# A change to a kernel

A Trainium2 kernel in raw Bass. Each change is traced through the code before it is run; then its result is given, and at the end why.

## The inputs

The reference program's inputs, by name, type and shape:

~~~text
L0_attn_X: float32 [2, 1024, 256]
L0_attn_ln_g: float32 [256]
L0_attn_ln_b: float32 [256]
L0_attn_Wq: float32 [256, 256]
L0_attn_bq: float32 [256]
L0_attn_Wk: float32 [256, 256]
L0_attn_bk: float32 [256]
L0_attn_Wv: float32 [256, 256]
L0_attn_bv: float32 [256]
L0_attn_Wo: float32 [256, 256]
L0_attn_bo: float32 [256]
L0_ffn_U: float32 [8, 256, 64]
L0_ffn_V: float32 [8, 64, 256]
L0_ffn_W1: float32 [256, 256]
L0_ffn_b1: float32 [256]
L0_ffn_W2: float32 [256, 8]
L0_ffn_b2: float32 [8]
~~~

## The kernel

This version passes the check below. Parts that the changes do not touch are left out, as marked.

~~~python
from contextlib import ExitStack
import concourse.bass as bass
from concourse import mybir
ALU = mybir.AluOpType
ACT = mybir.ActivationFunctionType
AX = mybir.AxisListType
F32 = mybir.dt.float32
F32R = mybir.dt.float32r
BF16 = mybir.dt.bfloat16
I32 = mybir.dt.int32
P = 128
HEADS = 16
DH = 16
HPG = 4
GROUPS = HEADS // HPG
VW = 32
CHUNK = 512
TPC = CHUNK // P
LN_EPS = 1e-5
MASKED = -1e30
RSQRT_MAGIC = float(0x5F3759DF)
DVE_RING, ACT_RING = 4, 3
PROBS = 3
ROWS = 3 * DH
HALF = P // 2
def max_units(chunk):
    units = []
    for t in range(chunk * TPC, (chunk + 1) * TPC):
        for k0 in range(0, (t + 1) * P, CHUNK):
            w = min(CHUNK, (t + 1) * P - k0)
            n = 2 if w <= 2 * P else 1
            units += [(t, k0, w, m, n, k0 + w == (t + 1) * P) for m in range(0, 2, n)]
    return units
def first_query(c, kt):
    return max(kt * P, c * CHUNK)
def block_of(n, chunks):
    return n // (chunks * GROUPS), n // GROUPS % chunks, n % GROUPS
def paced(items, k0, k1):
    total, at, out = sum(w for w, _ in items), 0, []
    for w, ev in items:
        out.append((k0 + (k1 - k0) * (at + w / 2) / total, ev))
        at += w
    return out
def project(b, c, ks):
    return [(0.4, ("xt", b, c, k)) for k in ks]
def finish(b, c, ks):
    ts = range(c * TPC, (c + 1) * TPC, 2)
    return ([(0.7, ("norm", b, c, k)) for k in ks] + [(1.7, ("r1", b, t)) for t in ts]
            + [(0.7, ("ln", 2, b, c, part)) for part in range(4)] + [(0.5, ("x1t", b, c, k)) for k in ks]
            + [(1.7, ("h", b, c, k)) for k in ks] + [(0.9, ("lg", b, c)), (0.1, ("weigh", b, c)), (0.9, ("alpha", b, c))])
def mixture(b, c):
    ts = range(c * TPC, (c + 1) * TPC)
    out = []
    for t in range(ts[0], ts[-1] + 3):
        out += [(1.7, ("vx", b, t))] * (t in ts) + [(0.5, ("avt", b, t - 1))] * (t - 1 in ts) + [(1.7, ("u", b, t - 2))] * (t - 2 in ts)
    out += [(0.5, ("ln", 3, b, c, 0)), (0.9, ("ln", 3, b, c, 1))]
    for i in range(2):
        out += [(0.5, ("ln", 3, b, c, 2 + i)), (0.0, ("store", b, c, i))]
    return out
def program_order(batches, chunks, parts):
    ks = range(parts)
    blocks = batches * chunks * GROUPS
    units = [max_units(c) for c in range(chunks)]
    todo = [(n, u) for n in range(blocks) for u in range(len(units[block_of(n, chunks)[1]]))]
    track = [(n, kt) for n in range(blocks) for kt in range(TPC * (block_of(n, chunks)[1] + 1))]
    begins = [track.index((n, 0)) for n in range(blocks)]
    last_kt = [TPC * (block_of(n, chunks)[1] + 1) - 1 for n in range(blocks)]
    needed = [sum(1 for m, _ in todo if m <= n) for n in range(blocks)]
    half = begins[chunks * GROUPS]
    qk1 = [(1.7, ("qk", 1, m, c, 1)) for c in range(chunks) for m in ks] + [(1.7, ("qk", 1, m, 0, 0)) for m in ks]
    ln1 = [(1.0, ("ln", 1, 1, c, part)) for c in range(chunks) for part in range(4)]
    side = paced([(1.7, ("v", 0, t)) for t in (4, 6)], 0, 2) + paced(ln1, 0.5, 5)
    side += paced([e for c in range(chunks) for e in project(1, c, ks)], 4, 6) + paced(qk1, 6, 16)
    side += paced([(1.7, ("qk", 1, m, 1, 0)) for m in ks], 17, 20)
    side += [(begins[GROUPS] + 12.0, ("load", 1, 0)), (begins[GROUPS] + 14.0, ("bo", 1, 0))]
    side += paced(finish(0, 0, ks), begins[GROUPS] + 3.5, begins[GROUPS] + 16) + paced(mixture(0, 0), begins[GROUPS] + 16, half + 0.5)
    side += paced([(1.7, ("v", 1, t)) for t in (0, 2, 4, 6)], half + 0.05, half + 5)
    side += paced(finish(0, 1, ks), half + 3.5, half + 13) + paced(mixture(0, 1), half + 13, half + 25)
    side += [(half + 14.0, ("load", 1, 1)), (half + 16.0, ("bo", 1, 1))]
    side += paced(finish(1, 0, ks), half + 25, half + 34) + paced(mixture(1, 0), half + 34, half + 47.5)
    side.sort(key=lambda e: e[0])
    order = [("load", 0, 0), ("weights", 0), ("load", 0, 1)]
    order += [("ln", 1, 0, c, part) for c in range(chunks) for part in range(4)]
# ... lines 84 to 88 left out
    def issue_max(upto):
        nonlocal issued
        while issued < min(upto, len(todo)):
            n, u = todo[issued]
            order.append(("max", n, u))
            issued += 1
            if issued in needed:
                order.append(("split", needed.index(issued)))
                due.append((issued + 2, needed.index(issued)))
            while due and issued >= due[0][0]:
                order.append(("rows", due.pop(0)[1]))
    def rows_upto(n):
        while due and due[0][1] <= n:
            order.append(("rows", due.pop(0)[1]))
    course = [(0, needed[0] + 3)] + [(begins[n] - 3.5, needed[n] + 2) for n in range(2, blocks)] + [(len(track), len(todo))]
    def target(k):
        for (k0, n0), (k1, n1) in zip(course, course[1:]):
            if k < k1:
                return n0 + (n1 - n0) * (k - k0) / (k1 - k0)
        return len(todo)
# ... lines 109 to 113 left out
                issue_max(issued + 1)
        order += [("kload", 0, g, c) for g in range(GROUPS)]
    order.append(("early", 1))
    for k in range(len(track) + 3):
        for m in range(2):
            if k < len(track):
                n, kt = track[k]
# ... lines 121 to 130 left out
            issue_max(int(target(k + (m + 1) / 2)))
            if 2 <= k < len(track) + 2 and m == 0 and track[k - 2][1] == last_kt[track[k - 2][0]]:
                order += [("drain", track[k - 2][0]), ("spread", track[k - 2][0])]
            while side and side[0][0] < k + (m + 1) / 2:
                order.append(side.pop(0)[1])
        if 0 < k <= len(track):
            order.append(("value", *track[k - 1]))
    order += [e for _, e in finish(1, chunks - 1, ks)] + [e for _, e in mixture(1, chunks - 1)]
    return order
def block_kernel(nc, x, vecs, rows, wq, wk, wv, wo, w1, w2, vt, ut, out):
    NB, S, D = x.shape
    T = S // P
    C = S // CHUNK
    KC = D // P
    E = w2.shape[1]
    ER = vt.shape[1]
    RC = ER // P
    G = GROUPS
    units = [max_units(c) for c in range(C)]
    order = program_order(NB, C, KC)
    x_v = x.rearrange("b (t p) d -> b p t d", p=P)
    out_v = out.rearrange("b (t p) d -> b p t d", p=P)
    with ExitStack() as ctx:
        def sb(name, shape, dt=F32):
            return ctx.enter_context(nc.sbuf_tensor(name, shape, dt))
        def sem(name):
            return ctx.enter_context(nc.semaphore(name))
# ... lines 158 to 164 left out
        cols = sb("cols", [P, 5, KC])
        flat = sb("flat", [P, 2 * D + E])
        ident = sb("ident", [P, P])
        ident_b = sb("ident_b", [P, P], BF16)
        mask = sb("mask", [P, P], BF16)
        x_in = sb("x_in", [P, T, D])
        x1 = sb("x1", [P, T, D])
        xt = sb("xt", [P, C, KC, CHUNK])
        qk = sb("qk", [P, 2, 2, C, KC, CHUNK])
        va = sb("va", [P, T, HEADS, DH, 2])
        stq = [sb(f"stq{g}", [P, 2, CHUNK], F32R) for g in range(G)]
        stk = [sb(f"stk{g}", [P, C, 2, CHUNK], F32R) for g in range(G)]
        pr = [sb(f"pr{i}", [P, HPG, CHUNK]) for i in range(PROBS)]
        mx = sb("mx", [P, 2, C, 2, 2, TPC])
        mhl = sb("mhl", [P, 2, 2, 2, 2, TPC], F32R)
        mrow = sb("mrow", [4 * HPG * 2, 2, P], F32R)
        av_raw = sb("av_raw", [P, 2, CHUNK])
        o_t = sb("o_t", [P, KC, 2, CHUNK])
        st6 = sb("st6", [P, 3, TPC, 6])
        mv = sb("mv", [P, 3, TPC, 2])
        nv = sb("nv", [P, 4, TPC])
        rstd = sb("rstd", [P, 3, TPC])
        lg = sb("lg", [P, C, TPC, E])
        le = sb("le", [P, C, TPC, E])
        sm = sb("sm", [P, C, TPC])
        alpha = sb("alpha", [P, C, TPC, E])
# ... lines 191 to 194 left out
        ps = ctx.enter_context(nc.psum_tensor("ps", [P, 8, CHUNK], F32))
# ... lines 196 to 198 left out
        s_w = {n: sem(f"s_w_{n}") for n in ("qk", "v", "o", "1", "2", "vt", "ut")}
# ... lines 200 to 203 left out
        s_stack_init = sem("s_stack_init")
        s_ones = sem("s_ones")
# ... lines 206 to 210 left out
        s_dve_full = sem("s_dve_full")
        s_dve_free = sem("s_dve_free")
        s_high = sem("s_high")
        s_stk = [[sem(f"s_stk{g}_{c}") for c in range(C)] for g in range(G)]
        s_stq = [sem(f"s_stq{g}") for g in range(G)]
        s_split = sem("s_split")
        s_rows = [sem(f"s_rows{i}") for i in range(2)]
        s_causal = sem("s_causal")
        s_value = sem("s_value")
        s_drain = sem("s_drain")
        s_spread = [sem(f"s_spread{i}") for i in range(2)]
        s_norm = sem("s_norm")
        s_x1 = sem("s_x1_done")
        s_logits = sem("s_logits")
        s_weighed = sem("s_weighed")
        s_y = sem("s_y")
        s_out = [sem(f"s_out{c}") for c in range(C)]
        def count(*kinds):
            return {ev: n + 1 for n, ev in enumerate(e for e in order if e[0] in kinds)}
        def count_ln(w):
            return {ev: n + 1 for n, ev in enumerate(e for e in order if e[0] == "ln" and e[1] == w and e[4] >= 2)}
        n_act = count("xt", "score", "x1t", "h", "avt")
        n_dve = count("qk", "v", "max", "rows", "r1", "lg", "vx", "u")
        n_high = count("qk")
        n_ln1, n_ln2, n_ln3 = count_ln(1), count_ln(2), count_ln(3)
        n_weigh, n_logits = count("weigh"), count("lg")
        n_split = count("split")
        n_value, n_norm = count("value"), count("norm")
        LOADS = 16 * 4
        def place(n):
            return block_of(n, C)
        def last_kt(c):
            return TPC * (c + 1) - 1
        def on_diagonal(n, kt):
            return kt >= place(n)[1] * TPC
        n_causal = {ev: n + 1 for n, ev in enumerate(e for e in order if e[0] == "value" and on_diagonal(*e[1:]))}
        dve_at, dve_before = {}, {}
        filled, at = [0] * DVE_RING, 0
        for ev in n_dve:
# ... lines 250 to 255 left out
        def act_bank(ev):
            return ps[:, DVE_RING + (n_act[ev] - 1) % ACT_RING, :]
        def dve_bank(ev):
            return ps[:, dve_at[ev], :]
        def dve_pair(ev):
            return ps[:, dve_at[ev]:dve_at[ev] + 2, :]
        def strip(i, n=ROWS):
            return slice(i * HALF, i * HALF + n)
        def probs(n, kt):
            return pr[(n_value["value", n, kt] - 1) % PROBS]
        def tile(t):
            return slice(t * P, (t + 1) * P)
        def normed(b, t):
            return x1[:, t, :] if b else pr[t // TPC][:, t % TPC // 2, t % 2 * D:(t % 2 + 1) * D]
        block = ctx.enter_context(nc.Block())
        @block.sync
        def _(sp):
            def weight(dst, src, name):
                sp.dma_start(dst, src.rearrange("(k p) n -> p k n", p=P)).then_inc(s_w[name], 16)
            for ev in order:
                kind, b = ev[:2]
# ... lines 277 to 289 left out
                if kind == "early":
                    for c in range(C):
                        sp.dma_start(x1[:, c * TPC:(c + 1) * TPC, :], x_v[b, :, c * TPC:(c + 1) * TPC, :]).then_inc(s_early[c], 16)
                    weight(w_o[:], wo, "o")
                    weight(w_1[:], w1, "1")
# ... lines 295 to 297 left out
                if kind in ("kload", "qload"):
                    _, _, g, c = ev
                    w = 1 if kind == "kload" else 0
                    sp.wait_ge(s_dve_free, n_dve["qk", b, KC - 1, c, w])
                    if kind == "kload" and b == 0 and c == 0:
                        sp.wait_ge(s_stack_init, g + 1)
                    if kind == "kload" and b:
                        sp.wait_ge(s_act_full, n_act["score", ((b - 1) * C + C - 1) * G + g, last_kt(C - 1), 1, 1])
                    if kind == "qload" and b + c:
                        n = (b * C + c - 1) * G + g
                        sp.wait_ge(s_act_full, n_act["score", n, last_kt(place(n)[1]), 1, 1])
                    done = s_stk[g][c] if kind == "kload" else s_stq[g]
                    to = stk[g][:, c] if kind == "kload" else stq[g]
                    for i in range(2):
                        head = slice((2 * g + i) * DH, (2 * g + i + 1) * DH)
                        both, one = strip(i, 2 * DH), slice(i * HALF + 2 * DH, i * HALF + ROWS)
                        if kind == "kload":
                            first, second = qk[head, 1, :, c], qk[head, 1, 0, c]
                        else:
                            high = qk[head, 0, 0, c].rearrange("p m s -> p (m s)").unsqueeze(1)
                            first, second = high.to_broadcast([DH, 2, KC * CHUNK]), qk[head, 0, 1, c]
                        sp.dma_start(to[both].bitcast(F32), first).then_inc(done, 16)
                        sp.dma_start(to[one].bitcast(F32), second).then_inc(done, 16)
                if kind == "rows":
                    n = ev[1]
                    g = place(n)[2]
                    sp.wait_ge(s_dve_free, n_dve[ev])
                    for i in range(2):
                        sp.dma_start(stq[g][i * HALF + ROWS:i * HALF + ROWS + 2].bitcast(F32),
                                     mrow[i * 4 * TPC:(i + 1) * 4 * TPC, n % 2, :].bitcast(F32)).then_inc(s_rows[n % 2], 16)
                if kind == "spread":
                    n = ev[1]
                    b, c, g = place(n)
                    sp.wait_ge(s_drain, n + 1)
                    if b + c:
                        before = divmod(b * C + c - 1, C)
                        sp.wait_ge(s_dve_full, n_dve["r1", before[0], before[1] * TPC + TPC - 2])
                    sp.dma_start(o_t[g % 2 * HALF:(g % 2 + 1) * HALF, g // 2], av_raw[:, n % 2, :]).then_inc(s_spread[n % 2], 16)
                if kind == "store":
                    _, _, c, i = ev
                    t = c * TPC + 2 * i
                    sp.wait_ge(s_y, n_ln3["ln", 3, b, c, 2 + i])
                    sp.dma_start(out_v[b, :, t:t + 2, :], x1[:, t:t + 2, :]).then_inc(s_out[c], 16)
            for c in range(C):
                sp.wait_ge(s_out[c], 16 * 2 * NB)
        @block.gpsimd
        def _(pool):
            pool.memset(ident[:], 0.0).then_inc(s_ident, 1)
            pool.wait_ge(s_ident, 1)
            pool.affine_select(out=ident[:], in_=ident[:], compare_op=ALU.not_equal, fill=1.0, base=0,
                               pattern=[[-1, P]], channel_multiplier=1).then_inc(s_ident, 1)
            for g in range(G):
                pool.memset(stk[g][:].bitcast(F32), -1.0).then_inc(s_stack_init, 1)
            pool.memset(ident_b[:], 0.0).then_inc(s_mask, 1)
            pool.memset(mask[:], 0.0).then_inc(s_mask, 1)
            pool.wait_ge(s_mask, 2)
            pool.affine_select(out=ident_b[:], in_=ident_b[:], compare_op=ALU.not_equal, fill=1.0, base=0,
                               pattern=[[-1, P]], channel_multiplier=1).then_inc(s_mask, 1)
            pool.affine_select(out=mask[:], in_=mask[:], compare_op=ALU.is_ge, fill=MASKED, base=0,
                               pattern=[[-1, P]], channel_multiplier=1).then_inc(s_mask, 1)
            pool.memset(va[:, :, :, :, 1:], 1.0).then_inc(s_ones, 1)
            for ev in order:
                kind, b = ev[:2]
                if kind == "bo":
                    c = ev[2]
                    if b + c == 0:
                        pool.wait_ge(s_flat, 16)
                    if b == 0:
                        pool.wait_ge(s_xh, n_ln1["ln", 1, 0, c, 3])
                    for t in range(c * TPC, (c + 1) * TPC):
                        if t % 2 == 0:
                            pool.wait_ge(s_x[t // 2], 16 * (b + 1))
                        pool.tensor_tensor(x_in[:, t, :], x_in[:, t, :], flat[:, D:2 * D], ALU.add).then_inc(s_bo, 1)
                if kind == "value" and ev in n_causal:
                    _, n, kt = ev
                    q0 = kt * P % CHUNK
                    blk = probs(n, kt)[:, :, q0:q0 + P]
                    pool.wait_ge(s_act_free, n_act["score", n, kt, 1, 1])
                    pool.affine_select(out=blk, in_=blk, compare_op=ALU.is_ge, fill=0.0, base=0,
                                       pattern=[[0, HPG], [1, P]], channel_multiplier=-1).then_inc(s_causal, 1)
        @block.scalar
        def _(act):
            act.wait_ge(s_cols, 16)
            nc.scalar.activation(le[:, 0, 0, 0:1], cols[:, 0, 0:1], ACT.Exp)
            for ev in order:
# ... lines 383 to 394 left out
                if kind == "qk":
                    _, _, m, c, w = ev
                    act.wait_ge(s_dve_full, n_dve[ev])
                    if b and m == 0:
                        for g in range(G):
                            act.wait_ge(s_stk[g][c] if w else s_stq[g], LOADS * (((b - 1) + 1) if w else (b - 1) * C + c + 1))
                    nc.scalar.activation(qk[:, w, 0, c, m].bitcast(F32R), dve_bank(ev),
                                         ACT.Identity, bias=cols[:, 2 + w, m:m + 1]).then_inc(s_high, 1)
                if kind == "score":
                    _, n, kt, m, i = ev
                    at0 = first_query(place(n)[1], kt) % CHUNK
                    if m == i == 0 and n_value["value", n, kt] > PROBS:
                        act.wait_ge(s_value, n_value["value", n, kt] - PROBS)
                    act.wait_ge(s_act_full, n_act[ev])
                    nc.scalar.activation(probs(n, kt)[:, 2 * i + m, at0:], act_bank(ev)[:, at0:],
                                         ACT.Exp, scale=DH ** -0.5).then_inc(s_act_free, 1)
                if kind == "drain":
                    n = ev[1]
                    act.wait_ge(s_value, n_value["value", n, last_kt(place(n)[1])])
                    if n >= 2:
                        act.wait_ge(s_spread[n % 2], 16 * (n // 2))
                    nc.scalar.activation(av_raw[:, n % 2, :], values_bank, ACT.Copy).then_inc(s_drain, 1)
                if kind == "weigh":
                    c = ev[2]
                    act.wait_ge(s_logits, n_logits["lg", b, c])
                    nc.scalar.activation(le[:, c], lg[:, c], ACT.Exp).then_inc(s_weighed, 1)
                if kind == "avt":
                    t = ev[2]
                    act.wait_ge(s_act_full, n_act[ev])
                    if t >= 2:
                        act.wait_ge(s_dve_full, n_dve["u", b, t - 2])
                    nc.scalar.activation(avt[:, t % 2, :], act_bank(ev), ACT.Copy).then_inc(s_act_free, 1)
        @block.vector
        def _(dve):
            done = [0]
            def link(ins):
                done[0] += 1
                ins.then_inc(s_dve, 1)
                dve.wait_ge(s_dve, done[0])
            def statistics(w, ts, src):
                for i, t in ts:
                    ins = nc.vector.bn_stats(st6[:, w, i, :], src(t))
                link(ins)
                for i, t in ts:
                    ins = nc.vector.bn_aggr(mv[:, w, i, :], st6[:, w, i, :])
                link(ins)
            def make_rstd(w):
                v, i, yy, t = (nv[:, n, :] for n in range(4))
                link(nc.vector.tensor_scalar(v, mv[:, w, :, 1], LN_EPS, None, ALU.add))
                link(nc.vector.tensor_scalar(i.bitcast(I32), v.bitcast(I32), 1, None, ALU.logical_shift_right))
                link(nc.vector.tensor_scalar(yy.bitcast(I32), i.bitcast(I32), -1.0, RSQRT_MAGIC, ALU.mult, ALU.add))
                for step in range(3):
                    link(nc.vector.tensor_tensor(t, yy, yy, ALU.mult))
                    link(nc.vector.scalar_tensor_tensor(i, t, -0.5, v, ALU.mult, ALU.mult))
                    dst = rstd[:, w, :] if step == 2 else yy
                    link(nc.vector.scalar_tensor_tensor(dst, i, 1.5, yy, ALU.add, ALU.mult))
            def normalize(w, ts, dst, src, done_):
                for i, t in ts:
                    ins = nc.vector.tensor_scalar(dst(t), src(t), mv[:, w, i, 0:1], rstd[:, w, i:i + 1], ALU.subtract, ALU.mult)
                ins.then_inc(done_, 1)
            def residual(t):
                return x_in[:, t, :]
            def mixed(t):
                return x1[:, t, :]
            for ev in order:
                kind, b = ev[:2]
                if kind == "ln":
# ... lines 462 to 477 left out
                    elif w == 2:
                        if part == 2 and b == 0:
                            dve.wait_ge(s_act_full, n_act["xt", 1, c, KC - 1])
                        if part == 2 and b:
                            dve.wait_ge(s_out[c], 16 * 2 * b)
                        normalize(1, ts, mixed, residual, s_x1)
                    else:
                        normalize(2, ts, mixed, mixed, s_y)
                if kind == "qk":
                    _, _, m, c, w = ev
                    if n_high[ev] == 1:
                        dve.wait_ge(s_cols, 16)
                        dve.wait_ge(s_flat, 16)
                    dve.wait_ge(s_high, n_high[ev])
                    nc.vector.scalar_tensor_tensor(
                        qk[:, w, 1, c, m].bitcast(F32R), dve_bank(ev), cols[:, 2 + w, m:m + 1],
                        qk[:, w, 0, c, m], ALU.add, ALU.subtract).then_inc(s_dve_free, 1)
                if kind == "v":
                    t = ev[2]
                    dve.wait_ge(s_dve_full, n_dve[ev])
                    if b:
                        dve.wait_ge(s_value, n_value["value", b * C * G - 1, last_kt(C - 1)])
                    nc.vector.tensor_tensor(
                        va[:, t:t + 2, :, :, 0],
                        dve_bank(ev).rearrange("p (t h d) -> p t h d", t=2, h=HEADS),
                        flat[:, 0:D].rearrange("p (h d) -> p h d", h=HEADS).unsqueeze(1).to_broadcast([P, 2, HEADS, DH]),
                        ALU.add).then_inc(s_dve_free, 1)
                if kind == "max":
                    _, n, u = ev
# ... lines 507 to 509 left out
                    if u == 0 and n >= 2:
                        dve.wait_ge(s_split, n_split["split", n - 2])
                    dst = mx[:, n % 2, k0 // CHUNK, :, m:m + heads, t % TPC]
                    src = dve_pair(ev)[:, :, 0:heads * w].rearrange("p i (m k) -> p i m k", k=w)
                    nc.vector.tensor_reduce(dst, src, AX.X, ALU.max).then_inc(s_dve_free, 1)
                    newest = n_dve[ev]
                if kind == "split":
                    n = ev[1]
                    dve.wait_ge(s_dve_free, newest)
                    whole = mx[:, n % 2, 0]
                    for part in range(place(n)[1]):
                        link(nc.vector.tensor_tensor(whole, whole, mx[:, n % 2, part + 1], ALU.max))
                    if n >= 2:
                        dve.wait_ge(s_dve_full, n_dve["rows", n - 2])
                    link(nc.vector.tensor_copy(mhl[:, n % 2, :, 0], whole))
                    nc.vector.tensor_tensor(mhl[:, n % 2, :, 1], whole, mhl[:, n % 2, :, 0].bitcast(F32),
                                            ALU.subtract).then_inc(s_split, 1)
                if kind == "rows":
                    n = ev[1]
                    dve.wait_ge(s_dve_full, n_dve[ev])
                    if n >= 2:
                        dve.wait_ge(s_rows[n % 2], 32 * (n // 2))
                    nc.vector.tensor_copy(mrow[:, n % 2, :], dve_bank(ev)[0:4 * HPG * 2, 0:P]).then_inc(s_dve_free, 1)
                if kind == "norm":
                    _, _, c, k = ev
                    for n in range((b * C + c) * G + 2 * k, (b * C + c) * G + 2 * k + 2):
                        dve.wait_ge(s_spread[n % 2], 16 * (n // 2 + 1))
                    link(nc.vector.reciprocal(o_t[:, k, 1, :], o_t[:, k, 1, :]))
                    nc.vector.tensor_tensor(o_t[:, k, 0, :], o_t[:, k, 0, :], o_t[:, k, 1, :], ALU.mult).then_inc(s_norm, 1)
                if kind == "r1":
                    t = ev[2]
                    dve.wait_ge(s_dve_full, n_dve[ev])
                    dve.wait_ge(s_bo, b * T + t + 2)
                    nc.vector.tensor_tensor(x_in[:, t:t + 2, :], dve_bank(ev).rearrange("p (t d) -> p t d", t=2),
                                            x_in[:, t:t + 2, :], ALU.add).then_inc(s_dve_free, 1)
                if kind == "lg":
                    c = ev[2]
                    dve.wait_ge(s_dve_full, n_dve[ev])
                    b2 = flat[:, 2 * D:].unsqueeze(1).to_broadcast([P, TPC, E])
                    nc.vector.tensor_tensor(lg[:, c], dve_bank(ev)[:, 0:TPC * E].rearrange("p (t e) -> p t e", t=TPC), b2,
                                            ALU.add).then_inc(s_dve_free, 1)
                    dve.wait_ge(s_dve_free, n_dve[ev])
                    link(nc.vector.tensor_reduce(sm[:, c], lg[:, c], AX.X, ALU.max))
# ... lines 553 to 576 left out
        def _(pe):
            def take_act(ev):
                if n_act[ev] > ACT_RING:
                    pe.wait_ge(s_act_free, n_act[ev] - ACT_RING)
                return act_bank(ev)
            def take_dve(ev):
                if dve_before[ev]:
                    pe.wait_ge(s_dve_free, dve_before[ev])
                return dve_bank(ev)
            def weights(name, b, n=16):
                if b == 0:
                    pe.wait_ge(s_w[name], n)
            def product(out_, lhs, rhs, n):
                for k in range(n):
                    last = nc.tensor.matmul(out_, lhs(k), rhs(k), start=(k == 0), stop=(k == n - 1))
                return last
            pe.wait_ge(s_ident, 2)
            for ev in order:
# ... lines 595 to 621 left out
                if kind == "max":
# ... lines 623 to 625 left out
                    if u == 0:
                        pe.wait_ge(s_stq[g], LOADS * (b * C + c + 1))
                        for i in range(c + 1):
                            pe.wait_ge(s_stk[g][i], LOADS * (b + 1))
                        if n == 0:
                            pe.wait_ge(s_mask, 4)
                    take_dve(ev)
                    banks = dve_pair(ev)
                    for m in range(heads):
                        for i in range(2):
                            last = nc.tensor.matmul(banks[:, i, m * w:(m + 1) * w], stq[g][strip(i), m0 + m, tile(t % TPC)],
                                                    stk[g][strip(i), k0 // CHUNK, m0 + m, 0:w], start=(m == 0),
                                                    stop=(m == heads - 1 and not diagonal))
                    if diagonal:
                        for i in range(2):
                            last = nc.tensor.matmul(banks[:, i, 0:heads * w].rearrange("p (m k) -> p m k", k=w)[:, :, w - P:],
                                                    ident_b[:], mask[:].unsqueeze(1).to_broadcast([P, heads, P]),
                                                    start=False, stop=True)
                    last.then_inc(s_dve_full, 1)
                if kind == "rows":
                    n = ev[1]
                    pe.wait_ge(s_split, n_split["split", n])
                    nc.tensor.transpose(take_dve(ev)[0:4 * HPG * 2, 0:P],
                                        mhl[:, n % 2].rearrange("p i a m t -> p (i a m t)").bitcast(F32),
                                        ident[:]).then_inc(s_dve_full, 1)
                if kind == "score":
                    _, n, kt, m, i = ev
                    b, c, g = place(n)
                    at0 = first_query(c, kt) % CHUNK
                    if i == 0:
                        if kt == 0 and m == 0:
                            if n == 0:
                                pe.wait_ge(s_stack_init, G)
                            pe.wait_ge(s_rows[n % 2], 32 * (n // 2 + 1))
                        take_act(("score", n, kt, m, 1))
                    bank = take_act(ev)
                    nc.tensor.matmul(bank[:, at0:], stk[g][strip(i, ROWS + 2), kt // TPC, m, tile(kt % TPC)],
                                     stq[g][strip(i, ROWS + 2), m, at0:],
                                     start=True, stop=True).then_inc(s_act_full, 1)
                if kind == "value":
                    _, n, kt = ev
                    b, c, g = place(n)
                    at0 = first_query(c, kt) % CHUNK
                    if ev in n_causal:
                        pe.wait_ge(s_causal, n_causal[ev])
                    else:
                        pe.wait_ge(s_act_free, n_act["score", n, kt, 1, 1])
                    if n_value[ev] == 1:
                        pe.wait_ge(s_ones, 1)
                    if g == 0:
                        pe.wait_ge(s_dve_free, n_dve["v", b, kt // 2 * 2])
# ... lines 677 to 724 left out
def kernel(**inputs):
# ... lines 726 to 730 left out
    D = x.shape[-1]
    n = D // P
    def by_pairs(v):
        return v.reshape(-1, HEADS // HPG, 2, n, DH).transpose(0, 3, 1, 2, 4).reshape(v.shape)
    def by_partition(v):
        return v.reshape(n, P).T
# ... lines 737 to 748 left out
    for name, v in ins.items():
        v = np.ascontiguousarray(v)
        arrays[f"in_{name}"] = v
        args.append(nc.dram_tensor(f"in_{name}", v.shape, mybir.dt.from_np(v.dtype), kind="ExternalInput").ap())
    out = nc.dram_tensor("out_y", x.shape, mybir.dt.from_np(x.dtype), kind="ExternalOutput").ap()
# ... lines 754 to 757 left out
~~~

## The check

Each version is built for the chip and then run in the instruction-level simulator with its race detector on. The run must end, and the outputs must be finite and agree with the reference within bounds. A version can fail by a data race, a semaphore race, a deadlock, NaN or inf, wrong values, a read of memory that it has not written, or a refusal by the build. The simulator fills memory that was never written with NaN and refuses most reads of bytes that still belong to an earlier tile. The race detector takes semaphore waits and drains, with what follows from them, as order. Queue order serves between TensorE's matmuls and transposes, except in the row-tile case below; on another engine it does not order a compute instruction's write after an earlier compute instruction's read, whatever the distance. It also counts as data races, when nothing orders them, two engines on one PSUM bank and 32-partition quadrant, reads included; two matmuls from different row tiles of one tiling mode into one bank and quadrant; and two Pool instructions in which different Q7 cores both read or both write the same 16 partitions, the cores being counted from each operand's start partition. A wait on an engine's compute instruction covers its earlier compute instructions. Most reads of SBUF or PSUM bytes last written under another tensor's name are refused, padding included.

## Change 1, to the kernel above

~~~diff
--- before.py
+++ after.py
@@ -5,7 +5,6 @@
 ACT = mybir.ActivationFunctionType
 AX = mybir.AxisListType
 F32 = mybir.dt.float32
-F32R = mybir.dt.float32r
 BF16 = mybir.dt.bfloat16
 I32 = mybir.dt.int32
 P = 128
@@ -21,8 +20,9 @@
 RSQRT_MAGIC = float(0x5F3759DF)
 DVE_RING, ACT_RING = 4, 3
 PROBS = 3
-ROWS = 3 * DH
-HALF = P // 2
+TERMS, PARTS = 6, 3
+ROWS = TERMS * DH
+RES = 3
 def max_units(chunk):
     units = []
     for t in range(chunk * TPC, (chunk + 1) * TPC):
@@ -56,6 +56,20 @@
     out += [(0.5, ("ln", 3, b, c, 0)), (0.9, ("ln", 3, b, c, 1))]
     for i in range(2):
         out += [(0.5, ("ln", 3, b, c, 2 + i)), (0.0, ("store", b, c, i))]
+    return out
+def with_parts(order):
+    out, pending, age = [], None, 0
+    for ev in order:
+        if pending and ev[0] in ("kload", "qload"):
+            out.append(pending)
+            pending = None
+        out.append(ev)
+        age += 1
+        if pending and (ev[0] == "qk" or age > 3):
+            out.append(pending)
+            pending = None
+        if ev[0] == "qk":
+            pending, age = ("part", *ev[1:]), 0
     return out
 def program_order(batches, chunks, parts):
     ks = range(parts)
@@ -114,7 +128,7 @@
                 issue_max(issued + 1)
         order += [("kload", 0, g, c) for g in range(GROUPS)]
     order.append(("early", 1))
-    for k in range(len(track) + 3):
+    for k in range(len(track) + 5):
         for m in range(2):
             if k < len(track):
                 n, kt = track[k]
@@ -131,6 +145,9 @@
             issue_max(int(target(k + (m + 1) / 2)))
             if 2 <= k < len(track) + 2 and m == 0 and track[k - 2][1] == last_kt[track[k - 2][0]]:
                 order += [("drain", track[k - 2][0]), ("spread", track[k - 2][0])]
+            for behind, half, events in ((3, 1, ("invert", "back")), (4, 1, ("repeat",))):
+                if m == half and behind <= k < len(track) + behind and track[k - behind][1] == last_kt[track[k - behind][0]]:
+                    order += [(kind, track[k - behind][0]) for kind in events]
             while side and side[0][0] < k + (m + 1) / 2:
                 order.append(side.pop(0)[1])
         if 0 < k <= len(track):
@@ -147,7 +164,7 @@
     RC = ER // P
     G = GROUPS
     units = [max_units(c) for c in range(C)]
-    order = program_order(NB, C, KC)
+    order = with_parts(program_order(NB, C, KC))
     x_v = x.rearrange("b (t p) d -> b p t d", p=P)
     out_v = out.rearrange("b (t p) d -> b p t d", p=P)
     with ExitStack() as ctx:
@@ -170,15 +187,19 @@
         x_in = sb("x_in", [P, T, D])
         x1 = sb("x1", [P, T, D])
         xt = sb("xt", [P, C, KC, CHUNK])
-        qk = sb("qk", [P, 2, 2, C, KC, CHUNK])
+        qk = sb("qk", [P, 2, C, PARTS, KC, CHUNK], BF16)
+        res = sb("res", [P, RES, CHUNK])
         va = sb("va", [P, T, HEADS, DH, 2])
-        stq = [sb(f"stq{g}", [P, 2, CHUNK], F32R) for g in range(G)]
-        stk = [sb(f"stk{g}", [P, C, 2, CHUNK], F32R) for g in range(G)]
+        stq = [sb(f"stq{g}", [P, HPG, CHUNK], BF16) for g in range(G)]
+        stk = [sb(f"stk{g}", [P, C, HPG, CHUNK], BF16) for g in range(G)]
         pr = [sb(f"pr{i}", [P, HPG, CHUNK]) for i in range(PROBS)]
         mx = sb("mx", [P, 2, C, 2, 2, TPC])
-        mhl = sb("mhl", [P, 2, 2, 2, 2, TPC], F32R)
-        mrow = sb("mrow", [4 * HPG * 2, 2, P], F32R)
+        mres = sb("mres", [P, 2, 2, TPC])
+        mhl = sb("mhl", [P, 2, PARTS, 2, 2, TPC], BF16)
+        mrow = sb("mrow", [PARTS * HPG * TPC, 2, P], BF16)
         av_raw = sb("av_raw", [P, 2, CHUNK])
+        sums = sb("sums", [P, 2, HPG * CHUNK // P])
+        srow = sb("srow", [HPG, 2, CHUNK])
         o_t = sb("o_t", [P, KC, 2, CHUNK])
         st6 = sb("st6", [P, 3, TPC, 6])
         mv = sb("mv", [P, 3, TPC, 2])
@@ -211,6 +232,8 @@
         s_dve_full = sem("s_dve_full")
         s_dve_free = sem("s_dve_free")
         s_high = sem("s_high")
+        s_mid = sem("s_mid")
+        s_low = sem("s_low")
         s_stk = [[sem(f"s_stk{g}_{c}") for c in range(C)] for g in range(G)]
         s_stq = [sem(f"s_stq{g}") for g in range(G)]
         s_split = sem("s_split")
@@ -219,6 +242,9 @@
         s_value = sem("s_value")
         s_drain = sem("s_drain")
         s_spread = [sem(f"s_spread{i}") for i in range(2)]
+        s_invert = sem("s_invert")
+        s_back = [sem(f"s_back{i}") for i in range(2)]
+        s_repeat = [sem(f"s_repeat{i}") for i in range(2)]
         s_norm = sem("s_norm")
         s_x1 = sem("s_x1_done")
         s_logits = sem("s_logits")
@@ -231,12 +257,12 @@
             return {ev: n + 1 for n, ev in enumerate(e for e in order if e[0] == "ln" and e[1] == w and e[4] >= 2)}
         n_act = count("xt", "score", "x1t", "h", "avt")
         n_dve = count("qk", "v", "max", "rows", "r1", "lg", "vx", "u")
-        n_high = count("qk")
+        n_high, n_part = count("qk"), count("part")
         n_ln1, n_ln2, n_ln3 = count_ln(1), count_ln(2), count_ln(3)
         n_weigh, n_logits = count("weigh"), count("lg")
         n_split = count("split")
         n_value, n_norm = count("value"), count("norm")
-        LOADS = 16 * 4
+        LOADS = 16 * 6
         def place(n):
             return block_of(n, C)
         def last_kt(c):
@@ -259,8 +285,8 @@
             return ps[:, dve_at[ev], :]
         def dve_pair(ev):
             return ps[:, dve_at[ev]:dve_at[ev] + 2, :]
-        def strip(i, n=ROWS):
-            return slice(i * HALF, i * HALF + n)
+        def half_of(g):
+            return slice(g % 2 * (P // 2), (g % 2 + 1) * (P // 2))
         def probs(n, kt):
             return pr[(n_value["value", n, kt] - 1) % PROBS]
         def tile(t):
@@ -298,9 +324,7 @@
                 if kind in ("kload", "qload"):
                     _, _, g, c = ev
                     w = 1 if kind == "kload" else 0
-                    sp.wait_ge(s_dve_free, n_dve["qk", b, KC - 1, c, w])
-                    if kind == "kload" and b == 0 and c == 0:
-                        sp.wait_ge(s_stack_init, g + 1)
+                    sp.wait_ge(s_low, n_part["part", b, KC - 1, c, w])
                     if kind == "kload" and b:
                         sp.wait_ge(s_act_full, n_act["score", ((b - 1) * C + C - 1) * G + g, last_kt(C - 1), 1, 1])
                     if kind == "qload" and b + c:
@@ -310,21 +334,19 @@
                     to = stk[g][:, c] if kind == "kload" else stq[g]
                     for i in range(2):
                         head = slice((2 * g + i) * DH, (2 * g + i + 1) * DH)
-                        both, one = strip(i, 2 * DH), slice(i * HALF + 2 * DH, i * HALF + ROWS)
-                        if kind == "kload":
-                            first, second = qk[head, 1, :, c], qk[head, 1, 0, c]
-                        else:
-                            high = qk[head, 0, 0, c].rearrange("p m s -> p (m s)").unsqueeze(1)
-                            first, second = high.to_broadcast([DH, 2, KC * CHUNK]), qk[head, 0, 1, c]
-                        sp.dma_start(to[both].bitcast(F32), first).then_inc(done, 16)
-                        sp.dma_start(to[one].bitcast(F32), second).then_inc(done, 16)
+                        heads = slice(2 * i, 2 * i + 2)
+                        own = qk[head, w, c].rearrange("p n m s -> p n (m s)")
+                        row = 0
+                        for part_of_q, parts_of_k in ((0, 3), (1, 2), (2, 1)):
+                            rows_ = slice(row, row + parts_of_k * DH)
+                            row = rows_.stop
+                            src = own[:, 0:parts_of_k] if w else own[:, part_of_q:part_of_q + 1].to_broadcast([DH, parts_of_k, KC * CHUNK])
+                            sp.dma_start(to[rows_, heads], src).then_inc(done, 16)
                 if kind == "rows":
                     n = ev[1]
                     g = place(n)[2]
                     sp.wait_ge(s_dve_free, n_dve[ev])
-                    for i in range(2):
-                        sp.dma_start(stq[g][i * HALF + ROWS:i * HALF + ROWS + 2].bitcast(F32),
-                                     mrow[i * 4 * TPC:(i + 1) * 4 * TPC, n % 2, :].bitcast(F32)).then_inc(s_rows[n % 2], 16)
+                    sp.dma_start(stq[g][ROWS:ROWS + PARTS], mrow[:, n % 2, :]).then_inc(s_rows[n % 2], 16)
                 if kind == "spread":
                     n = ev[1]
                     b, c, g = place(n)
@@ -332,7 +354,18 @@
                     if b + c:
                         before = divmod(b * C + c - 1, C)
                         sp.wait_ge(s_dve_full, n_dve["r1", before[0], before[1] * TPC + TPC - 2])
-                    sp.dma_start(o_t[g % 2 * HALF:(g % 2 + 1) * HALF, g // 2], av_raw[:, n % 2, :]).then_inc(s_spread[n % 2], 16)
+                    sp.dma_start(o_t[half_of(g), g // 2, 0], av_raw[0:P:2, n % 2, :]).then_inc(s_spread[n % 2], 16)
+                    sp.dma_start(sums[:, n % 2], av_raw[1:P:VW, n % 2, :]).then_inc(s_spread[n % 2], 16)
+                if kind == "back":
+                    n = ev[1]
+                    sp.wait_ge(s_invert, n + 1)
+                    sp.dma_start(srow[:, n % 2], sums[:, n % 2]).then_inc(s_back[n % 2], 16)
+                if kind == "repeat":
+                    n = ev[1]
+                    g = place(n)[2]
+                    sp.wait_ge(s_back[n % 2], 16 * (n // 2 + 1))
+                    sp.dma_start(o_t[half_of(g), g // 2, 1],
+                                 srow[:, n % 2].unsqueeze(1).to_broadcast([HPG, DH, CHUNK])).then_inc(s_repeat[n % 2], 16)
                 if kind == "store":
                     _, _, c, i = ev
                     t = c * TPC + 2 * i
@@ -346,8 +379,6 @@
             pool.wait_ge(s_ident, 1)
             pool.affine_select(out=ident[:], in_=ident[:], compare_op=ALU.not_equal, fill=1.0, base=0,
                                pattern=[[-1, P]], channel_multiplier=1).then_inc(s_ident, 1)
-            for g in range(G):
-                pool.memset(stk[g][:].bitcast(F32), -1.0).then_inc(s_stack_init, 1)
             pool.memset(ident_b[:], 0.0).then_inc(s_mask, 1)
             pool.memset(mask[:], 0.0).then_inc(s_mask, 1)
             pool.wait_ge(s_mask, 2)
@@ -356,6 +387,10 @@
             pool.affine_select(out=mask[:], in_=mask[:], compare_op=ALU.is_ge, fill=MASKED, base=0,
                                pattern=[[-1, P]], channel_multiplier=1).then_inc(s_mask, 1)
             pool.memset(va[:, :, :, :, 1:], 1.0).then_inc(s_ones, 1)
+            pool.wait_ge(s_ones, 1)
+            for g in range(G):
+                pool.memset(stk[g][ROWS:ROWS + PARTS], -1.0).then_inc(s_stack_init, 1)
+                pool.wait_ge(s_stack_init, g + 1)
             for ev in order:
                 kind, b = ev[:2]
                 if kind == "bo":
@@ -368,6 +403,11 @@
                         if t % 2 == 0:
                             pool.wait_ge(s_x[t // 2], 16 * (b + 1))
                         pool.tensor_tensor(x_in[:, t, :], x_in[:, t, :], flat[:, D:2 * D], ALU.add).then_inc(s_bo, 1)
+                if kind == "part":
+                    _, _, m, c, w = ev
+                    pool.wait_ge(s_mid, n_part[ev])
+                    pool.tensor_tensor(qk[:, w, c, 2, m], res[:, n_part[ev] % RES], qk[:, w, c, 1, m],
+                                       ALU.subtract).then_inc(s_low, 1)
                 if kind == "value" and ev in n_causal:
                     _, n, kt = ev
                     q0 = kt * P % CHUNK
@@ -398,8 +438,12 @@
                     if b and m == 0:
                         for g in range(G):
                             act.wait_ge(s_stk[g][c] if w else s_stq[g], LOADS * (((b - 1) + 1) if w else (b - 1) * C + c + 1))
-                    nc.scalar.activation(qk[:, w, 0, c, m].bitcast(F32R), dve_bank(ev),
+                    nc.scalar.activation(qk[:, w, c, 0, m], dve_bank(ev),
                                          ACT.Identity, bias=cols[:, 2 + w, m:m + 1]).then_inc(s_high, 1)
+                if kind == "part":
+                    _, _, m, c, w = ev
+                    act.wait_ge(s_dve_free, n_dve["qk", b, m, c, w])
+                    nc.scalar.activation(qk[:, w, c, 1, m], res[:, n_part[ev] % RES], ACT.Copy).then_inc(s_mid, 1)
                 if kind == "score":
                     _, n, kt, m, i = ev
                     at0 = first_query(place(n)[1], kt) % CHUNK
@@ -412,7 +456,7 @@
                     n = ev[1]
                     act.wait_ge(s_value, n_value["value", n, last_kt(place(n)[1])])
                     if n >= 2:
-                        act.wait_ge(s_spread[n % 2], 16 * (n // 2))
+                        act.wait_ge(s_spread[n % 2], 32 * (n // 2))
                     nc.scalar.activation(av_raw[:, n % 2, :], values_bank, ACT.Copy).then_inc(s_drain, 1)
                 if kind == "weigh":
                     c = ev[2]
@@ -489,9 +533,11 @@
                         dve.wait_ge(s_cols, 16)
                         dve.wait_ge(s_flat, 16)
                     dve.wait_ge(s_high, n_high[ev])
+                    if n_high[ev] > RES:
+                        dve.wait_ge(s_low, n_high[ev] - RES)
                     nc.vector.scalar_tensor_tensor(
-                        qk[:, w, 1, c, m].bitcast(F32R), dve_bank(ev), cols[:, 2 + w, m:m + 1],
-                        qk[:, w, 0, c, m], ALU.add, ALU.subtract).then_inc(s_dve_free, 1)
+                        res[:, n_high[ev] % RES], dve_bank(ev), cols[:, 2 + w, m:m + 1],
+                        qk[:, w, c, 0, m], ALU.add, ALU.subtract).then_inc(s_dve_free, 1)
                 if kind == "v":
                     t = ev[2]
                     dve.wait_ge(s_dve_full, n_dve[ev])
@@ -521,20 +567,27 @@
                         link(nc.vector.tensor_tensor(whole, whole, mx[:, n % 2, part + 1], ALU.max))
                     if n >= 2:
                         dve.wait_ge(s_dve_full, n_dve["rows", n - 2])
-                    link(nc.vector.tensor_copy(mhl[:, n % 2, :, 0], whole))
-                    nc.vector.tensor_tensor(mhl[:, n % 2, :, 1], whole, mhl[:, n % 2, :, 0].bitcast(F32),
-                                            ALU.subtract).then_inc(s_split, 1)
+                    link(nc.vector.tensor_copy(mhl[:, n % 2, 0], whole))
+                    link(nc.vector.tensor_tensor(mres[:], whole, mhl[:, n % 2, 0], ALU.subtract))
+                    link(nc.vector.tensor_copy(mhl[:, n % 2, 1], mres[:]))
+                    nc.vector.tensor_tensor(mhl[:, n % 2, 2], mres[:], mhl[:, n % 2, 1], ALU.subtract).then_inc(s_split, 1)
                 if kind == "rows":
                     n = ev[1]
                     dve.wait_ge(s_dve_full, n_dve[ev])
                     if n >= 2:
-                        dve.wait_ge(s_rows[n % 2], 32 * (n // 2))
-                    nc.vector.tensor_copy(mrow[:, n % 2, :], dve_bank(ev)[0:4 * HPG * 2, 0:P]).then_inc(s_dve_free, 1)
+                        dve.wait_ge(s_rows[n % 2], 16 * (n // 2))
+                    nc.vector.tensor_copy(mrow[:, n % 2, :], dve_bank(ev)[0:PARTS * HPG * TPC, 0:P]).then_inc(s_dve_free, 1)
+                if kind == "invert":
+                    n = ev[1]
+                    dve.wait_ge(s_spread[n % 2], 32 * (n // 2 + 1))
+                    if n >= 2:
+                        dve.wait_ge(s_back[n % 2], 16 * (n // 2))
+                    nc.vector.reciprocal(sums[:, n % 2], sums[:, n % 2]).then_inc(s_invert, 1)
                 if kind == "norm":
                     _, _, c, k = ev
                     for n in range((b * C + c) * G + 2 * k, (b * C + c) * G + 2 * k + 2):
-                        dve.wait_ge(s_spread[n % 2], 16 * (n // 2 + 1))
-                    link(nc.vector.reciprocal(o_t[:, k, 1, :], o_t[:, k, 1, :]))
+                        dve.wait_ge(s_spread[n % 2], 32 * (n // 2 + 1))
+                        dve.wait_ge(s_repeat[n % 2], 16 * (n // 2 + 1))
                     nc.vector.tensor_tensor(o_t[:, k, 0, :], o_t[:, k, 0, :], o_t[:, k, 1, :], ALU.mult).then_inc(s_norm, 1)
                 if kind == "r1":
                     t = ev[2]
@@ -633,8 +686,8 @@
                     banks = dve_pair(ev)
                     for m in range(heads):
                         for i in range(2):
-                            last = nc.tensor.matmul(banks[:, i, m * w:(m + 1) * w], stq[g][strip(i), m0 + m, tile(t % TPC)],
-                                                    stk[g][strip(i), k0 // CHUNK, m0 + m, 0:w], start=(m == 0),
+                            last = nc.tensor.matmul(banks[:, i, m * w:(m + 1) * w], stq[g][0:ROWS, 2 * i + m0 + m, tile(t % TPC)],
+                                                    stk[g][0:ROWS, k0 // CHUNK, 2 * i + m0 + m, 0:w], start=(m == 0),
                                                     stop=(m == heads - 1 and not diagonal))
                     if diagonal:
                         for i in range(2):
@@ -645,9 +698,8 @@
                 if kind == "rows":
                     n = ev[1]
                     pe.wait_ge(s_split, n_split["split", n])
-                    nc.tensor.transpose(take_dve(ev)[0:4 * HPG * 2, 0:P],
-                                        mhl[:, n % 2].rearrange("p i a m t -> p (i a m t)").bitcast(F32),
-                                        ident[:]).then_inc(s_dve_full, 1)
+                    nc.tensor.matmul(take_dve(ev)[0:PARTS * HPG * TPC, 0:P], mhl[:, n % 2].rearrange("p a i m t -> p (a i m t)"),
+                                     ident_b[:], start=True, stop=True).then_inc(s_dve_full, 1)
                 if kind == "score":
                     _, n, kt, m, i = ev
                     b, c, g = place(n)
@@ -656,11 +708,11 @@
                         if kt == 0 and m == 0:
                             if n == 0:
                                 pe.wait_ge(s_stack_init, G)
-                            pe.wait_ge(s_rows[n % 2], 32 * (n // 2 + 1))
+                            pe.wait_ge(s_rows[n % 2], 16 * (n // 2 + 1))
                         take_act(("score", n, kt, m, 1))
                     bank = take_act(ev)
-                    nc.tensor.matmul(bank[:, at0:], stk[g][strip(i, ROWS + 2), kt // TPC, m, tile(kt % TPC)],
-                                     stq[g][strip(i, ROWS + 2), m, at0:],
+                    nc.tensor.matmul(bank[:, at0:], stk[g][0:ROWS + PARTS, kt // TPC, 2 * i + m, tile(kt % TPC)],
+                                     stq[g][0:ROWS + PARTS, 2 * i + m, at0:],
                                      start=True, stop=True).then_inc(s_act_full, 1)
                 if kind == "value":
                     _, n, kt = ev
~~~

### Trace

1. Hunks in order.
 - Constants: `F32R` and `HALF` go; `TERMS, PARTS = 6, 3` gives `ROWS` = 96; `RES = 3`.
 - `with_parts` adds a "part" event per "qk".
 - `program_order` gains "invert", "back" and "repeat" per block, and two more trips.
 - Buffers: `qk`, `stq`, `stk`, `mhl`, `mrow` become bf16; `res`, `mres`, `sums`, `srow` are new.
 - Semaphores: `s_mid`, `s_low`, `s_invert`, `s_back[2]`, `s_repeat[2]` are new; `LOADS` = 96.
 - Sync: six loads per kload/qload, one "rows" DMA, two "spread" DMAs, "back", "repeat".
 - Pool: the memset covers only rows 96..98 of `stk`; "part" subtracts.
 - Scalar: bf16 high part, "part" copy, drain waits 32 per spread.
 - Vector: `res` with a ring wait, three-way split, "invert", "norm" without reciprocal.
 - TensorE: contraction of 96 or 99 rows, "rows" as a bf16 matmul.

2. `with_parts`: can part n fall out of step with qk n? A new "qk" is appended, then the pending part, then the new part becomes pending, so the order is qk1, qk2, part1, and so on. Any kload or qload flushes first. Thus `n_part` of a part equals `n_high` of its qk, and `res[:, n % RES]` matches on all three engines.

3. `res` ring: qk 4 writes slot 1, last used by qk 1. `dve.wait_ge(s_low, n_high[ev] - RES)` waits for 1, which Pool increments after ACT's `s_mid`, so both readers are finished. Part 1 stands right after qk 2 at the latest, before qk 4 on every queue, so no cycle forms. Reuse of `qk` in batch 1: ACT waits for `s_stk`/`s_stq` of the earlier batch; those loads waited for `s_low`, which follows the DVE and Pool reads of the same bytes.

4. Load shapes. Source `own[:, 0:3]` is [16, 3, 1024] and the destination `to[0:48, 2i:2i+2]` is [48, 2, 512]: 49152 elements each, row d*3+part. The q side repeats one part per row. The blocks 48, 32 and 16 rows end at 96 = `ROWS`. Head index 2*i+m agrees with `probs(n, kt)[:, 2 * i + m, at0:]`. Six loads of 16 make `LOADS` = 96.

5. `stk` initialisation: rows 96..98 come from Pool, rows 0..95 from the DMAs. Max reads only `0:ROWS`; the first score waits `s_stack_init` for G. The removed kload wait protected bytes that no longer overlap. The memset at partition 96 shifts the core mapping, but `pool.wait_ge(s_ones, 1)` before it and a wait after each memset order these instructions against their neighbours.

6. Row of maxima. `mhl[:, n % 2]` flattens as (a i m t) = 48 columns; the matmul with `ident_b` gives [48, 128]. `stq[g][96:99]` takes 3*4*512 = 6144 = 48*128 elements in the same order. `ident_b` is ready since the first max waited `s_mask` for 4. One DMA of 16 per block agrees with 16*(n//2+1) at the score and 16*(n//2) at the DVE. `mres` is rewritten only after later `link` waits, which cover the last reader.

7. Space: `qk` drops from 32768 to 24576 bytes per partition; `res` 6144, `srow` 4096, `sums` 128 and `mres` 64 are added; `mhl` and `mrow` shrink by 64 and 512. Net growth is 1664 bytes, which is small; the total cannot be formed from the printed lines. Left-out lines could name `F32R` or `strip`; nothing printed does.

8. Spread: `va` interleaves value and one, so even rows of `av_raw` are values (64 rows) and rows 1, 33, 65, 97 are sums. 4*512 = 128*16 fits `sums`. Each block adds 32 to `s_spread[n % 2]`; drain n waits 32*(n//2), so spreads n-2 and n never share a flight.

9. When do the new events occur? Blocks 0..3 have four tracks each: last tracks 3, 7, 11, 15. Spread is at last+2 (m = 0), invert/back at last+3 (m = 1), repeat at last+4 (m = 1). So block 0 has spread at 5, back at 6, repeat at 7; block 2 has spread at 13, back at 14, repeat at 15. The loop variable named `half` shadows the earlier one only after `side` is built from it.

10. `sums` slot 0: could spread 2 overwrite it while back 0 still reads? SP itself ran `sp.wait_ge(s_back[n % 2], 16 * (n // 2 + 1))` for repeat 0 at track 7, before issuing spread 2 at 13. That read has completed.

11. `srow` slot 0: repeat 0 reads `srow[:, 0]` by DMA at 7, and back 2 writes `srow[:, 0]` at 14. What waits for repeat 0's read? Back 2 waits only `sp.wait_ge(s_invert, n + 1)` with value 3. Invert 2 waits `s_spread[0]` for 64 and `s_back[0]` for 16. Back 0's completion precedes repeat 0, so it says nothing about it. The only wait on `s_repeat` is in "norm".

12. Does "norm" come early enough? `finish(0, 0, ks)` is paced from `begins[GROUPS] + 3.5` = 19.5, and back 2 is at 14. No. The remaining possible link is DMA queue order: spread 2 is issued after repeat 0, and its completion is waited for. The Trainium skill's DMA page states that completion is not FIFO per issuing engine and gives order only through the completion semaphore. The transfers also have different leading dims (4 partitions for the repeat's source, 64 and 4 for the spreads), so engine sets need not agree. The write and the earlier read are therefore unordered.

13. The same gap touches the semaphore. Repeat 2 adds to `s_repeat[0]` without waiting for repeat 0, and norm waits `s_repeat[0]` for 16 for block 0. The skill's DMA page warns that two DMAs in flight on one semaphore can fill the count together. This is a second fault, met later: repeat 2 at 15 and the wait near 19.8, after back 2 at 14.

14. `o_t[..., 1]`: repeat 4 writes slots that norm(0, 0) read. Spread 4 on SP first waits `s_dve_full` for the last r1 of the earlier chunk, which follows both norms, so repeat 4 is ordered. Norm(0, 0, 1) needs repeat 3, issued at 19 (m = 1), and the side events of that half follow it; no cycle. The last block's repeat falls at len+3, inside `len(track) + 5`.

15. Weighing: the arithmetic, shapes, counts and liveness hold. The fault met first is back n writing `srow[:, n % 2]` against repeat n-2's read, first at n = 2, with no semaphore between. The shared `s_repeat` count is the second. Both depend on the detector not treating SP's DMA queue as ordered, which is what the skill supports. The forecast is a data race on `srow`.

Verdict before the run: it fails with a data race (chance of passing: 24 in 100).

### Result

The version failed with a semaphore race.

~~~text
SemaphoreRace: DVE (I-2214) waits for semaphore $152 s_repeat0 >= 16, which can be met by SP (I-180) (incremented it to 16) and also by SP (I-214) (incremented it to 32): on hardware the wait may pass after either.
~~~

## Trying a fix

Step 13 found it: `s_repeat0 >= 16` is norm's wait for block 0; repeat 0 gives 16, repeat 2 gives 32. SP must await repeat n-2 before "back" n, covering step 11's `srow` too. Separately, "invert" 12 precedes the second `r1` that spread 12 needs; one track later avoids that cycle.

~~~diff
--- before.py
+++ after.py
@@ -146,5 +146,5 @@
             if 2 <= k < len(track) + 2 and m == 0 and track[k - 2][1] == last_kt[track[k - 2][0]]:
                 order += [("drain", track[k - 2][0]), ("spread", track[k - 2][0])]
-            for behind, half, events in ((3, 1, ("invert", "back")), (4, 1, ("repeat",))):
+            for behind, half, events in ((4, 1, ("invert", "back")), (4, 1, ("repeat",))):
                 if m == half and behind <= k < len(track) + behind and track[k - behind][1] == last_kt[track[k - behind][0]]:
                     order += [(kind, track[k - behind][0]) for kind in events]
@@ -360,4 +360,6 @@
                     n = ev[1]
                     sp.wait_ge(s_invert, n + 1)
+                    if n >= 2:
+                        sp.wait_ge(s_repeat[n % 2], 16 * (n // 2))
                     sp.dma_start(srow[:, n % 2], sums[:, n % 2]).then_inc(s_back[n % 2], 16)
                 if kind == "repeat":
~~~

Repeat n now follows repeat n-2's increments, and "back" n follows its read. Inverting at track 74 left two maxima, five banks with `r1`, behind DVE's wait in a ring of four: a deadlock. At 75 both maxima precede it. Block 3 inverts in track 19, before norms near 19.8 and 20.4; the last repeat still fits `len(track) + 5`. Left-out lines, the space total and numerical bounds remain the risks. Chance of passing: 77 in 100.

The patched version passed the check.

The run confirms that the version passes in the simulator; it was not run on a chip. The wait in "back" cures the fault and gives up any overlap of "back" n with repeat n-2. Placed in "repeat", it would order the increments too, but would leave `srow` to the queue order between repeat n-2 and spread n. The later "invert" is not proven: no run showed a deadlock or tested that hunk alone, and the forecast's bank arithmetic rests in part on the left-out lines that set `dve_before`.

## Why change 1 failed

The deciding rule is that, among DMAs that share a completion semaphore, an increment which a wait did not count must be ordered after the wait or after the increments it counted. The message applies it. Before the change "norm" waited on `s_spread`, which drain's `16 * (n // 2)` protected. By the Trainium skill's DMA page a chip is probably spared: a repeat runs on k = 4 engines, and spread 2's first DMA, which invert 2 waits for, runs on all 16.

The trace in hindsight. Step 15 ranked the reported fault second because back 2, at 14, precedes repeat 2, at 15, and the wait near 19.8. That assumed that the detector would report the `srow` overlap first. No printed rule says so, and no run shows a race reported on `srow`. Step 15 also says that liveness holds, but no step compares "invert" 12, at track 74, with the second `r1`, near 75.6, that spread 12 awaits. By the try's count two maxima lie between them, so that statement is at least unproven.

The code offered a firmer comparison. `s_spread` is also shared by parity, but there drain n waits `32 * (n // 2)`, so spread 2 starts only after spread 0 has landed. `s_repeat` has no counterpart of that wait, which made the semaphore fault visible in the text.

Step 11 is right that no wait on `s_repeat` guards `srow`, but step 12 goes too far in calling the two unordered by the DMA page. Repeat 0, with k = 4, uses the lowest-numbered four engines, and spread 2's first DMA uses all 16 from the same queue. On one queue of one engine a later descriptor's completion means that an earlier one has finished reading, and invert 2 waits for spread 2. The patched version does not rest on that: the new wait in "back" holds the overwrite until repeat n-2 is complete.

To carry over. When a change adds DMAs that share completion semaphores by parity, check that the increments of each later DMA are ordered after every wait that does not count them, or after the increments that such a wait counts. A wait before issue for the previous DMA on that semaphore gives the second; a wait found only in the later consumer does not keep the two increments apart.
